# A change to a kernel

A Trainium2 kernel in raw Bass. Each change is traced through the code before it is run; then its result is given, and at the end why.

## The inputs

From the reference program:

~~~python
kernel_name = 'mk_rec_standalone_d1_rec_r8_f56a24'
_drawn_inputs = setup_inputs
def setup_inputs(seed: int=0):
    np.random.seed(seed)
    _w = jnp.asarray
    def _rec_inputs():
        import jax
        import jax.numpy as jnp
        _rk = jax.random.key(seed)
        r_users = jax.random.randint(jax.random.fold_in(_rk, 1), (1024,), 19, 49991, jnp.int32)
        return r_users
    r_users = _rec_inputs()
    def _L0_rec_setup():
        import jax, jax.numpy as jnp
        import numpy as np
        NUM_USERS = 6250
        NUM_ITEMS = 12500
        N_NODES = NUM_USERS + NUM_ITEMS
        NNZ = 250000
        LATENT = 64
        MINI = 16
        N_LAYERS = 3
        BATCH = 1024
        def _propagate(all_emb, rows, cols, vals):
            acc = all_emb
            x = all_emb
            for _ in range(N_LAYERS):
                x = jax.ops.segment_sum(vals[:, None] * x[cols], rows, num_segments=N_NODES)
                acc = acc + x
            return acc / (N_LAYERS + 1)
        def _upsample_nearest(x):
            idx = jnp.arange(LATENT) * MINI // LATENT
            return x[:, idx]
        key = jax.random.key(seed)
        ks = jax.random.split(key, 10)
        return {'emb_user': 0.1 * jax.random.normal(ks[0], (NUM_USERS, LATENT), jnp.float32), 'emb_item': 0.1 * jax.random.normal(ks[1], (NUM_ITEMS, LATENT), jnp.float32), 'bias_user': jnp.zeros((NUM_USERS, 1), jnp.float32), 'bias_item': jnp.zeros((NUM_ITEMS, 1), jnp.float32), 'mm_emb_user': 0.1 * jax.random.normal(ks[2], (NUM_USERS, MINI), jnp.float32), 'mm_emb_item': 0.1 * jax.random.normal(ks[3], (NUM_ITEMS, MINI), jnp.float32), 'graph_vals': jax.random.uniform(ks[4], (NNZ,), jnp.float32) / 32.0, 'users': jax.random.randint(ks[5], (BATCH,), 0, NUM_USERS, jnp.int32), 'graph_rows': jax.random.randint(ks[6], (NNZ,), 0, N_NODES, jnp.int32), 'graph_cols': jax.random.randint(ks[7], (NNZ,), 0, N_NODES, jnp.int32)}
    _L0_rec_all = _L0_rec_setup()
    _L0_rec_in = {k: v for k, v in _L0_rec_all.items() if k in ('emb_user', 'emb_item', 'bias_user', 'bias_item', 'mm_emb_user', 'mm_emb_item', 'graph_vals', 'graph_rows', 'graph_cols')}
    del _L0_rec_all
    return {'r_users': r_users, 'L0_rec_emb_user': _L0_rec_in['emb_user'], 'L0_rec_emb_item': _L0_rec_in['emb_item'], 'L0_rec_bias_user': _L0_rec_in['bias_user'], 'L0_rec_bias_item': _L0_rec_in['bias_item'], 'L0_rec_mm_emb_user': _L0_rec_in['mm_emb_user'], 'L0_rec_mm_emb_item': _L0_rec_in['mm_emb_item'], 'L0_rec_graph_vals': _L0_rec_in['graph_vals'], 'L0_rec_graph_rows': _L0_rec_in['graph_rows'], 'L0_rec_graph_cols': _L0_rec_in['graph_cols']}
def setup_inputs(seed=0):
    import zlib
    import numpy as np
    out = dict(_drawn_inputs(seed))
    spreads = {'L0_rec_bias_user': (0.0, 0.44), 'L0_rec_bias_item': (0.0, 0.1)}
    factors = {'L0_rec_emb_user': 8.0,
     'L0_rec_emb_item': 8.0,
     'L0_rec_mm_emb_user': 8.0,
     'L0_rec_mm_emb_item': 8.0,
     'L0_rec_graph_vals': 8.0}
    for name, (base, spread) in spreads.items():
        noise = np.random.default_rng([zlib.crc32(name.encode()), seed]).standard_normal(out[name].shape)
        drawn = base * np.exp(spread * noise) if base else spread * noise
        out[name] = jnp.asarray(drawn.astype(out[name].dtype))
    for name, factor in factors.items():
        out[name] = (out[name] * factor).astype(out[name].dtype)
    return out
~~~

## The kernel

This version passes the check below. Parts that the changes do not touch are left out, as marked.

~~~python
import itertools
from contextlib import ExitStack
import concourse.bass as bass
from concourse import mybir
FP32 = mybir.dt.float32
BF16 = mybir.dt.bfloat16
I32 = mybir.dt.int32
U16 = mybir.dt.uint16
U8 = mybir.dt.uint8
ALU = mybir.AluOpType
ACT = mybir.ActivationFunctionType
AX = mybir.AxisListType
P = 128
USERS, ITEMS, F, MINI = 6250, 12500, 64, 16
NODES = USERS + ITEMS
NNZ = 250000
BATCH = 1024
LAYERS = 3
TILES = -(-NODES // P)
LOG_N = 18
WIDE = (1 << LOG_N) // P
LOG_WIDE = LOG_N - 7
T = 1960
LAST_E = NNZ - (P - 1) * T
FILL_ROW = 255 * P
LIFT = 24
SENTINEL = -float(1 << 100)
SUPERS = -(-TILES // 2)
BLOCK = 4
CHUNK = P * BLOCK
RUNS = TILES + 2
PAD = BLOCK - 1
PER_SUPER = PAD * (RUNS - 1) + CHUNK - 1
REAL = -(-(NNZ + SUPERS * PER_SUPER) // CHUNK)
DUMMIES = REAL * CHUNK - NNZ
EXTRA = DUMMIES - SUPERS * PER_SUPER
NEVER = 1.0e6
HALF = 64
ROWS_M = 3 * HALF
MWIDE = 16 * ROWS_M
CHUNKS_M = 4 * ROWS_M
SKIP = CHUNKS_M - REAL
CH0 = SKIP // 8 * 8
CHUNKS = CHUNKS_M - CH0
BODIES = CHUNKS // 8
P0 = CH0 // 4
B_FIRST = (2 * HALF * 1024 - DUMMIES) // WIDE
B_EDGE = 2 * HALF * 1024 - DUMMIES - B_FIRST * WIDE
B_LEN = (HALF - B_FIRST) * WIDE
assert CH0 % 4 == 0 and BODIES * 8 == CHUNKS and 0 < B_EDGE < WIDE
PIECE_P = [(P0, HALF, HALF + P0), (HALF, 2 * HALF, 0), (2 * HALF, ROWS_M, 2 * HALF)]
UB = 64
MOST_BLOCKS = (NNZ + SUPERS * (PAD * TILES + PAD)) // BLOCK
UNITS = -(-(MOST_BLOCKS + TILES * UB) // UB)
IU = 8
ITERS = -(-UNITS // IU)
ITERS += ITERS % 2
UNITS = ITERS * IU
UCOLS = -(-UNITS // P)
POSTS = UNITS * UB
ROW = BLOCK * F + BLOCK // 2
HROW = ROW // 2
assert POSTS % P == 0 and (POSTS // P) % 4 == 0
HG = 14
PAIRS = HG // 2
HIST = T // HG
assert HIST * HG == T and HIST % 2 == 0
VALUES = TILES + 1
PASSES = [(k, [j for j in range(k - 1, -1, -1) if j >= 9] if k > LOG_WIDE else [],
           [j for j in range(k - 1, -1, -1) if j < 9 or k <= LOG_WIDE]) for k in range(1, LOG_N + 1)]
WITHIN = {7: 0, 8: 1, 2: 2, 3: 3, 4: 4, 5: 5, 6: 6, 0: 7, 1: 8, 9: 9, 10: 10}
UTILES = -(-USERS // P)
U_LANES = USERS - (UTILES - 1) * P
I_FIRST = UTILES * P - USERS
I_TILES = (NODES // P) - UTILES
I_LAST = NODES - (NODES // P) * P
PIECES = [(UTILES, UTILES + 12), (UTILES + 12, TILES), (0, UTILES)]
TOT_DONE = len(PIECES)
SPLIT = 21
SPLITS = TILES // SPLIT
assert SPLITS * SPLIT == TILES
PARTS = 3
XT = PARTS * F
NB = 500
MT = BATCH // P
def build(nc, users, emb_u, emb_i, bias_u, bias_i, mm_u, mm_i, vals, rows, cols, out):
    lanes_d = nc.dram_tensor("lanes_d", [1, CHUNKS_M * CHUNK], BF16)
    dummies_d = nc.dram_tensor("dummies_d", [1, B_LEN], I32)
    runs_d = nc.dram_tensor("runs_d", [1, CHUNKS_M * P], BF16)
    posts = nc.dram_tensor("posts", [POSTS + CHUNKS * P, ROW], FP32)
    bias_parts = nc.dram_tensor("bias_parts", [3, ITEMS], BF16)
    unit_map = nc.dram_tensor("unit_map", [P, UCOLS], I32)
    user_rows = nc.dram_tensor("user_rows", [P * UTILES, F], FP32)
    out_v = out.rearrange("(p m) n -> p m n", m=MT)
    posts_flat = posts.rearrange("r w -> (r w)")
    with ExitStack() as ctx:
        def sb(name, shape, dt):
            return ctx.enter_context(nc.sbuf_tensor(name, shape, dt))
        def sem(name):
            return ctx.enter_context(nc.semaphore(name))
# ... lines 101 to 127 left out
        def table(a, n, rows_=SUPERS):
            return total[0:rows_, a:a + n]
        W = RUNS + 1
# ... lines 131 to 203 left out
        zeros = sb("zeros", [P, RUNS], FP32)
        nothing = sb("nothing", [P, 512], BF16)
        wide_lane = sb("wide_lane", [P, P, 8], BF16)
        turn_i = sb("turn_i", [P, 8], I32)
# ... lines 208 to 223 left out
        psum = ctx.enter_context(nc.psum_tensor("psum", [P, 8, 512], FP32))
# ... lines 225 to 261 left out
        s_ahead = sem("s_ahead")
        s_lturn = sem("s_lturn")
        s_turned = sem("s_turned")
        s_novals = sem("s_novals")
        s_lanes = sem("s_lanes")
        s_lanesd = sem("s_lanesd")
        s_decoded = sem("s_decoded")
        s_uword = sem("s_uword")
        s_umap = sem("s_umap")
        s_uoff = sem("s_uoff")
        s_x1 = sem("s_x1")
        s_xr = sem("s_xr")
        s_x2 = sem("s_x2")
        s_x3 = sem("s_x3")
        s_taken = sem("s_taken")
        s_clean = sem("s_clean")
        s_idx = [sem(f"s_idx{h}") for h in range(2)]
        s_drow = [sem(f"s_drow{h}") for h in range(2)]
        s_rhot = sem("s_rhot")
        s_found = sem("s_found")
        s_placing = sem("s_placing")
        s_orders = sem("s_orders")
        s_pace = sem("s_pace")
        s_sppace = sem("s_sppace")
        s_ringed = sem("s_ringed")
        s_hots = sem("s_hots")
        s_sent = sem("s_sent")
        s_msg = sem("s_msg")
        s_scat = [sem(f"s_scat{h}") for h in range(2)]
        s_got = [sem(f"s_got{s}") for s in range(2)]
        s_spread = sem("s_spread")
        s_laned = sem("s_laned")
        s_copied = sem("s_copied")
        s_digits = sem("s_digits")
        s_power = sem("s_power")
        s_lows = sem("s_lows")
        s_unit = sem("s_unit")
        s_slots = sem("s_slots")
        s_add = sem("s_add")
        s_tot = sem("s_tot")
        s_who = sem("s_who")
        s_whoidx = sem("s_whoidx")
        s_whobias = sem("s_whobias")
        s_urows = sem("s_urows")
        s_uemb = sem("s_uemb")
        s_ut = sem("s_ut")
        s_stage = sem("s_stage")
        s_it = sem("s_it")
        s_bias = sem("s_bias")
        s_biasp = sem("s_biasp")
        s_biasd = sem("s_biasd")
        s_biast = sem("s_biast")
        s_part1 = sem("s_part1")
        s_rest1 = sem("s_rest1")
        s_part2 = sem("s_part2")
        s_part3 = sem("s_part3")
        s_placed = sem("s_placed")
        s_ustage = sem("s_ustage")
        s_u = sem("s_u")
        s_rate = sem("s_rate")
        s_sig = sem("s_sig")
        s_out = [sem(f"s_out{m}") for m in range(MT)]
        batches = [[(0, UTILES + 4 * n, 4)] for n in range(I_TILES // 4)] + [[(0, UTILES - 1, 1), (1, TILES - 2, 2)]]
        columns = [[(0, I_FIRST + 4 * P * n, 4 * P)] for n in range(I_TILES // 4)] + \
            [[(U_LANES, 0, I_FIRST), (P, ITEMS - I_LAST - P, P + I_LAST)]]
        def piece_of(n):
            return max(k + 1 for k, (a, b) in enumerate(PIECES) for _, t, m in batches[n] if t < b and a < t + m)
        def width(n):
            return sum(k for _, _, k in batches[n]) * P
        def pair(of, bit, way):
            at = WITHIN[bit] if way == 1 or bit < LOG_WIDE else bit - LOG_WIDE
            v = of[:, 0:WIDE].rearrange("p (a w c) -> p a w c", w=2, c=1 << at)
            return [v[:, :, 0, :]], [v[:, :, 1, :]]
        def merged(of, bit, way):
            if way == 2 and bit == 10:
                cuts = ((0, WIDE, WIDE // 2), (WIDE, MWIDE, HALF))
            elif way == 2:
                cuts = ((0, MWIDE, 512 if bit == 9 else 1 << (bit - LOG_WIDE)),)
            else:
                cuts = ((0, MWIDE, 1 << WITHIN[bit]),)
            views = [of[:, a:b].rearrange("p (a w c) -> p a w c", w=2, c=c) for a, b, c in cuts]
            return [v[:, :, 0, :] for v in views], [v[:, :, 1, :] for v in views]
        def group(of, g):
            if g == 2:
                return [of[:, WIDE:MWIDE].rearrange("p (k o s) -> p o k s", o=2, s=HALF)]
            return [of[:, 0:WIDE].rearrange("p (o k s) -> p o k s", o=2, s=P)[:, :, :, g * HALF:(g + 1) * HALF]]
        def by_row(of, p):
            if p == 2 * HALF:
                return of[:, WIDE:MWIDE].rearrange("p (k o s) -> p s o k", o=2, s=HALF)
            s, n = (HALF + P0, HALF - P0) if p == P0 else (0, HALF)
            return of[:, 0:WIDE].rearrange("p (o k s) -> p s o k", o=2, s=P)[:, s:s + n, :, :]
        MSTEPS_HIGH = [16, 15, 14, 13, 12, 11, 10, 9]
        MSTEPS_LOW = [8, 7, 6, 5, 4, 3, 2, 1, 0]
        TURNS = 2 * (LOG_N - LOG_WIDE)
        SORT_STEPS = sum(len(a) + len(b) for _, a, b in PASSES)
        STRETCHES = [(sum(len(b) for k, a, b in PASSES if not a), True)]
        for k, second_way, first_way in PASSES:
            if second_way:
                STRETCHES += [(len(second_way), True), (len(first_way), k < LOG_N)]
        assert sum(n for n, _ in STRETCHES) == SORT_STEPS
        KEY_SORTED = SORT_STEPS + 4 * TURNS
        KEY_M1 = KEY_SORTED + 6
        KEY_HIGH = KEY_M1 + 2 + len(MSTEPS_HIGH)
        KEY_M2 = KEY_HIGH + 6
        KEY_LOW = KEY_M2 + len(MSTEPS_LOW)
        KEY_M3 = KEY_LOW + 6
        LOAD_HIGH = SORT_STEPS + 2 + len(MSTEPS_HIGH)
        LOAD_LOW = LOAD_HIGH + len(MSTEPS_LOW)
# ... lines 370 to 375 left out
        AT_SORTED = (SORT_STEPS + TURNS) % 2
        AT_M1 = 1 - AT_SORTED
        AT_HIGH = (AT_M1 + 1 + len(MSTEPS_HIGH)) % 2
        AT_M2 = 1 - AT_HIGH
        AT_LOW = (AT_M2 + len(MSTEPS_LOW)) % 2
        AT_M3 = 1 - AT_LOW
        AHEADS = SORT_STEPS + 1 + len(MSTEPS_HIGH) + len(MSTEPS_LOW)
        block = ctx.enter_context(nc.Block())
        @block.sync
        def _(sp):
# ... lines 386 to 430 left out
            sp.wait_ge(s_decoded, 1)
            for layer in range(LAYERS):
                done = layer * CHUNKS
                sp.wait_ge(s_x3, (layer + 1) * SPLITS)
                with sp.Fori(0, BODIES) as i:
                    for h in range(2):
                        sp.wait_ge(s_hots, i * 8 + (done + h * 4 + 4))
                        sp.sem_inc(s_sppace, 1)
                        sp.dma_start(idx[h], lanes_d[0:1, bass.ds(i * (8 * CHUNK) + (CH0 + h * 4) * CHUNK, 4 * CHUNK)].broadcast_to([P, 4 * CHUNK])).then_inc(s_idx[h], 16)
                        if layer == 0:
                            sp.wait_ge(s_rhot, i * 2 + (h + 1))
                            sp.sem_inc(s_sppace, 1)
                            sp.dma_start(runs_r[h], runs_d[0:1, bass.ds(i * (8 * P) + (CH0 + h * 4) * P, 4 * P)].broadcast_to([P, 4 * P])).then_inc(s_drow[h], 16)
                for h in range(2):
                    sp.wait_ge(s_scat[h], 64 * BODIES * (layer + 1))
                with sp.Fori(0, ITERS // 2) as i:
                    for s in range(2):
                        sp.wait_ge(s_digits, i * 2 + (layer * ITERS + s + 1))
                        sp.sem_inc(s_sppace, 1)
                        sp.dma_start(got[s], posts_flat[bass.ds(i * (2 * IU * UB * ROW) + s * IU * UB * ROW, IU * UB * ROW)].rearrange(
                            "(u p w) -> p u w", u=IU, w=HROW)).then_inc(s_got[s], 16)
# ... lines 452 to 462 left out
        def _(act):
# ... lines 464 to 469 left out
            def ahead():
                if steps:
                    act.wait_ge(s_load, steps)
                else:
                    act.wait_ge(s_vals, 32)
                    act.wait_ge(s_blank, 4)
                if turns:
                    act.wait_ge(s_lturn, 4 * turns)
                nc.scalar.activation(loads[1 - at][:, 0:WIDE], loads[at][:, 0:WIDE], ACT.Copy).then_inc(s_ahead, 1)
            def mask_of(n):
                act.wait_ge(s_greater, n + 1)
                if n >= 2:
                    act.wait_ge(s_load, n - 1)
                nc.scalar.activation(masks[n % 2].bitcast(FP32), greater[n % 2], ACT.Relu).then_inc(s_mask, 1)
            def bring():
                act.wait_ge(s_load, steps)
                for b in range(4):
                    act.wait_ge(s_turned, 8 * turns + 4 + b + 1)
                    nc.scalar.activation(loads[1 - at][:, b * 512:(b + 1) * 512], psum[:, 4 + b, :],
                                         ACT.Copy).then_inc(s_lturn, 1)
            for count, turn_after in STRETCHES:
                mask_of(steps)
# ... lines 492 to 500 left out
            for b in range(4):
                act.wait_ge(s_turned, TN_M1 + 6 + b + 1)
                nc.scalar.activation(loads[AT_M1][:, b * 512:(b + 1) * 512], psum[:, 6 + b % 2, :], ACT.Copy).then_inc(s_lturn, 1)
            def ahead_m(n, at):
                act.wait_ge(s_load, n)
                nc.scalar.activation(loads[1 - at], loads[at], ACT.Copy).then_inc(s_ahead, 1)
            act.wait_ge(s_novals, 1)
            act.wait_ge(s_lturn, LT_M1)
# ... lines 509 to 512 left out
            for b in range(6):
                act.wait_ge(s_turned, TN_M2 + 6 + b + 1)
                nc.scalar.activation(loads[AT_M2][:, b * 512:(b + 1) * 512], psum[:, 6 + b % 2, :], ACT.Copy).then_inc(s_lturn, 1)
            act.wait_ge(s_lturn, LT_M2)
            for n in range(len(MSTEPS_LOW)):
                ahead_m(LOAD_HIGH + n, (AT_M2 + n) % 2)
            act.wait_ge(s_load, LOAD_LOW)
            for b in range(6):
                act.wait_ge(s_turned, TN_M3 + 6 + b + 1)
                nc.scalar.activation(loads[AT_M3][:, b * 512:(b + 1) * 512], psum[:, 6 + b % 2, :], ACT.Copy).then_inc(s_lturn, 1)
            act.wait_ge(s_decoded, 1)
            act.wait_ge(s_x0, 1)
            act.wait_ge(s_zeroed, 64)
            def cast_one(layer, q):
                a, b = q * SPLIT, (q + 1) * SPLIT
                nc.scalar.activation(xparts[:, a:b, 0, :], new3[:, a:b, :], ACT.Copy).then_inc(s_x1, 1)
            def cast_two(layer, q):
                a, b = q * SPLIT, (q + 1) * SPLIT
                act.wait_ge(s_xr, layer * SPLITS + q + 1)
                nc.scalar.activation(xparts[:, a:b, 1, :], rest[q % 2], ACT.Copy).then_inc(s_x2, 1)
            for layer in range(LAYERS):
                done = layer * CHUNKS
                if layer:
                    act.wait_ge(s_add, layer * ITERS + 2)
                cast_one(layer, 0)
                for q in range(SPLITS):
                    if q + 1 < SPLITS:
                        cast_one(layer, q + 1)
                    cast_two(layer, q)
                with act.Fori(0, BODIES) as i:
                    for n in range(8):
                        h, c = n // 4, n % 4
                        if c == 0:
                            act.wait_ge(s_ringed, i * 2 + (layer * BODIES * 2 + h + 1))
                        act.wait_ge(s_sent, i * 8 + (done + n + 5))
                        for b in range(BLOCK):
                            of = msg[:, n, b // 2 * HROW + b % 2 * F:b // 2 * HROW + b % 2 * F + F]
                            last = nc.scalar.activation(of, psum[:, n, b * F:(b + 1) * F], ACT.Copy,
                                                        scale=vring[:, h, c * BLOCK + b:c * BLOCK + b + 1])
                        last.then_inc(s_msg, 1)
                with act.Fori(0, ITERS // 2) as i:
                    for s in range(2):
                        it = layer * ITERS + s
                        act.wait_ge(s_got[s], i * 16 + (layer * ITERS // 2 + 1) * 16)
                        act.wait_ge(s_unit, i * 2 + (it + 1))
                        nc.scalar.activation(lanes_c[s], lanes_t[s], ACT.Copy).then_inc(s_laned, 1)
                        nc.scalar.activation(high[s], got_high[s], ACT.Copy).then_inc(s_copied, 1)
                        for k, scale in enumerate((2.0 ** -15, 2.0 ** -23)):
                            last = nc.scalar.activation(digits[s][:, k, :].rearrange("p (u w) -> p u w", u=IU), got_byte[s][k],
                                                        ACT.Copy, scale=scale)
                        last.then_inc(s_digits, 1)
            def stage(n):
                act.wait_ge(s_tot, TOT_DONE - len(PIECES) + piece_of(n))
                if n >= 2:
                    act.wait_ge(s_it, n - 1)
                for q, t, k in batches[n]:
                    last = nc.scalar.activation(
                        istage[:, n % 2, q:q + k, :, :],
                        total[:, t * F:(t + k) * F].rearrange("p (t o f) -> p t o f", t=k, o=1).broadcast_to([P, k, 2, F]),
                        ACT.Copy, scale=1.0 / (LAYERS + 1))
                last.then_inc(s_stage, 1)
            def second(n):
                act.wait_ge(s_rest1, n + 1)
                w = width(n)
                if n >= 2:
                    act.wait_ge(s_placed, n - 1)
                nc.scalar.activation(part2[:, n % 2, 0:w], rest1[:, n % 2, 0:w], ACT.Copy).then_inc(s_part2, 1)
            stage(0)
            stage(1)
            for n in range(len(batches)):
                act.wait_ge(s_it, n + 1)
                for c, a, w in columns[n]:
                    last = nc.scalar.activation(items_12[:, a:a + w], psum[:, n % 2, c:c + w], ACT.Copy)
                last.then_inc(s_part1, 1)
                if n >= 1:
                    second(n - 1)
                if n + 2 < len(batches):
                    stage(n + 2)
            second(len(batches) - 1)
            act.wait_ge(s_uemb, 16 * MT)
            nc.scalar.activation(ustage, who_emb.rearrange("p m (o f) -> p m o f", o=1).broadcast_to([P, MT, 2, F]),
                                 ACT.Copy, scale=1.0 / (LAYERS + 1)).then_inc(s_ustage, 1)
            act.wait_ge(s_whobias, 16 * MT)
            act.sem_inc(s_sig, MT)
            def rate(j, first):
                for m in range(MT):
                    act.wait_ge(s_rate, j * MT + (m + 1))
                    if not first:
                        act.wait_ge(s_out[m], j * 16)
                    nc.scalar.activation(rated[:, m, :], psum[:, m, 0:NB], ACT.Sigmoid,
                                         bias=who_bias[:, m:m + 1]).then_inc(s_sig, 1)
            rate(0, True)
            with act.Fori(1, ITEMS // NB) as j:
                rate(j, False)
        @block.gpsimd
        def _(pool):
# ... lines 609 to 619 left out
            def greater_of(j, way):
                low, high = pair(keys[at], j, way)
                if steps:
                    pool.wait_ge(s_key, steps + 4 * turns)
                if steps >= 2:
                    pool.wait_ge(s_mask, steps - 1)
                nc.gpsimd.tensor_tensor(greater[steps % 2].rearrange("p (a c) -> p a c", c=low[0].shape[2]), low[0], high[0],
                                        ALU.subtract).then_inc(s_greater, 1)
# ... lines 628 to 641 left out
            pool.wait_ge(s_zeroed, 64)
            for layer in range(LAYERS):
                done = layer * CHUNKS
                pool.wait_ge(s_taken, (layer + 1) * SPLITS)
                pool.wait_ge(s_x3, (layer + 1) * SPLITS)
                pool.memset(new[:, :], 0.0).then_inc(s_clean, 1)
                with pool.Fori(0, BODIES) as i:
                    for n in range(8):
                        h, c = n // 4, n % 4
                        pool.wait_ge(s_msg, i * 8 + (done + n + 9))
                        pool.sem_inc(s_pace, 1)
                        pool.indirect_dma_start(
                            out=posts[:, :], out_offset=bass.IndirectOffsetOnAxis(ap=dring[:, h, c:c + 1], axis=0),
# ... lines 655 to 666 left out
        def _(dve):
            chain = [0]
            def link(ins):
                chain[0] += 1
                ins.then_inc(s_dve, 1)
                dve.wait_ge(s_dve, chain[0])
# ... lines 673 to 678 left out
            nc.vector.memset(zeros[:, :], 0.0)
            nc.vector.memset(nothing[:, :], 0.0)
            nc.vector.memset(xparts[:, TILES, :, :], 0.0)
            nc.vector.memset(edge_i, (SUPERS << 23) | ((RUNS - 1) << 15))
            link(nc.vector.memset(ones_f[:, :], 1.0))
            dve.wait_ge(s_const, 9)
            dve.sem_inc(s_blank, 1)
            nc.vector.tensor_copy(lane_f[:, 0:1], lane_i[:, :])
            nc.vector.tensor_copy(iota_r[:, :], iota_i[:, :])
# ... lines 688 to 714 left out
            def hot_group(i, s, first):
                if not first:
                    dve.wait_ge(s_hotused, i * 2 + (s - 1))
                of = [b[:, bass.ds(i * (2 * HG) + s * HG, HG)].rearrange("p (g o c) -> p g o c", o=1, c=2) for b in (col_b, row_b)]
                split = SUPERS * HG
                for x, a, n in ((0, 0, SUPERS), (1, split, VALUES)):
                    last = nc.vector.tensor_tensor(hots[s][:, a:a + n * HG].rearrange("p (g v c) -> p g v c", g=PAIRS, c=2),
                                                   of[x].broadcast_to([P, PAIRS, n, 2]),
                                                   value_no[:, 0:n, :].rearrange("p (o v) c -> p o v c", o=1).broadcast_to([P, PAIRS, n, 2]),
                                                   ALU.is_equal)
                last.then_inc(s_hot, 1)
            for s in range(2):
                hot_group(0, s, True)
            with dve.Fori(1, HIST // 2) as i:
                for s in range(2):
# ... lines 730 to 756 left out
            link(nc.vector.tensor_copy(each, each_i))
            dve.sem_inc(s_sums, 1)
            dve.wait_ge(s_above, 1)
            link(nc.vector.tensor_scalar(cum, cum, above, None, ALU.add))
# ... lines 761 to 789 left out
            link(nc.vector.scalar_tensor_tensor(delta[:, 1:TILES + 1], start[:, 1:TILES + 1], -1.0 / BLOCK, blocks[:, 0:TILES], ALU.mult, ALU.add))
            dve.sem_inc(s_delta, 1)
            link(nc.vector.memset(dflat, 0.0))
            dve.wait_ge(s_dturn, 1)
# ... lines 794 to 858 left out
            def short_runs(v):
                if len(v.shape) > 3 or v.shape[2] < 512:
                    return v
                if v.shape[1] > 1:
                    return v.rearrange("p a (x c) -> p x a c", c=256)
                return v.rearrange("p a (y x c) -> p x (a y) c", y=2, c=256)
            def follow(n, aheads, low_v, high_v, low_vto, high_vto, mask):
                dve.wait_ge(s_mask, n + 1)
                dve.wait_ge(s_ahead, aheads)
                for v, to, m in zip(high_v, low_vto, mask):
                    nc.vector.copy_predicated(short_runs(to), short_runs(m), short_runs(v))
                for v, to, m in zip(low_v, high_vto, mask):
                    last = nc.vector.copy_predicated(short_runs(to), short_runs(m), short_runs(v))
                last.then_inc(s_load, 1)
            def order_keys(n, keyed, low, high, low_to, high_to):
                if n:
                    dve.wait_ge(s_key, keyed)
                    dve.wait_ge(s_greater, n)
                nc.vector.tensor_tensor(low_to[0], low[0], high[0], ALU.min)
                nc.vector.tensor_tensor(high_to[0], low[0], high[0], ALU.max).then_inc(s_key, 1)
            late_step = []
            def carry():
                for n, j, way, frm in late_step:
                    low, high = pair(loads[frm], j, way)
                    mask = [masks[n % 2].rearrange("p (a c) -> p a c", c=low[0].shape[2])]
                    follow(n, n + 1, low, high, *pair(loads[1 - frm], j, way), mask)
                late_step.clear()
            def step(j, way):
                order_keys(steps, steps + 4 * turns, *pair(keys[at], j, way), *pair(keys[1 - at], j, way))
                carry()
                late_step.append((steps, j, way, at))
            def bring():
                for b in range(4):
                    dve.wait_ge(s_turned, 8 * turns + b + 1)
                    nc.vector.tensor_copy(keys[1 - at][:, b * 512:(b + 1) * 512], psum[:, 4 + b, :]).then_inc(s_key, 1)
            dve.wait_ge(s_vals, 32)
            for k, second_way, first_way in PASSES:
# ... lines 896 to 908 left out
                else:
                    dve.sem_inc(s_flipped, 1)
                for j in first_way:
                    step(j, 1)
# ... lines 913 to 931 left out
            mask = [mmasks[n % 2][:, 0:16 * HALF].rearrange("p (o k s) -> p o k s", o=2, s=HALF)]
            compare(n, KEY_M1 + 1, group(keys[a], 0), group(keys[b], 2), group(keys[b], 0), group(keys[b], 2), mask, True)
            dve.wait_ge(s_mask, n + 1)
            dve.wait_ge(s_load, n)
# ... lines 936 to 938 left out
            def merge(n, j, way, keyed, at):
                low, high = merged(keys[at], j, way)
                at_m = itertools.accumulate([0] + [v.shape[1] * v.shape[2] for v in low])
                mask = [mmasks[n % 2][:, a:a + v.shape[1] * v.shape[2]].rearrange("p (a c) -> p a c", c=v.shape[2])
                        for a, v in zip(at_m, low)]
                compare(n, keyed, low, high, *merged(keys[1 - at], j, way), mask)
                follow(n, n, *merged(loads[at], j, way), *merged(loads[1 - at], j, way), mask)
# ... lines 946 to 955 left out
            link(nc.vector.tensor_scalar(bits_m, keys[AT_LOW].bitcast(I32), 7, 255, ALU.logical_shift_right, ALU.bitwise_and))
            nc.vector.tensor_copy(lanes_b, bits_m)
            link(nc.vector.tensor_scalar(bits_r, keys[AT_LOW].bitcast(I32).rearrange("p (c b l) -> p c b l", b=BLOCK, l=P)[:, :, 0, :],
                                         15, 255, ALU.logical_shift_right, ALU.bitwise_and))
            nc.vector.tensor_copy(runs_b.rearrange("p (c l) -> p c l", l=P), bits_r).then_inc(s_lanes, 1)
            for b in range(6):
                dve.wait_ge(s_turned, TN_M3 + b + 1)
                nc.vector.tensor_copy(keys[AT_M3][:, b * 512:(b + 1) * 512], psum[:, 6 + b % 2, :]).then_inc(s_key, 1)
            dve.wait_ge(s_key, KEY_M3)
            dve.wait_ge(s_lturn, LT_M3)
            dve.wait_ge(s_lanes, 1)
            key_i, other_i = keys[AT_M3].bitcast(I32), keys[1 - AT_M3].bitcast(I32)
            link(nc.vector.tensor_scalar(bits_m, key_i, P - 1, None, ALU.bitwise_and))
            link(nc.vector.tensor_scalar(other_i, key_i, 23, 255, ALU.logical_shift_right, ALU.bitwise_and))
            flat_v, flat_l = (of[:, :, :].rearrange("p c b -> p (c b)") for of in (vals_m, lanes_m))
            for p, e, s in PIECE_P:
                to = slice((p - P0) * 16, (e - P0) * 16)
                of_rows = "p (s o k) -> p s o k"
                nc.vector.tensor_copy(flat_v[:, to].rearrange(of_rows, o=2, k=8), by_row(loads[AT_M3], p))
                nc.vector.tensor_copy(flat_l[:, to].rearrange(of_rows, o=2, k=8), by_row(bits_m, p))
                to = slice((p - P0) * 4, (e - P0) * 4)
                firsts = slice(0, 8, 4)
                last = nc.vector.tensor_copy(order_m[0:1, to].rearrange(of_rows, o=2, k=2), by_row(other_i, p)[0:1, :, :, firsts])
            link(last)
            link(nc.vector.tensor_scalar(order_m[0:1, :], order_m[0:1, :], 1.0, 0.0, ALU.subtract, ALU.max))
            link(nc.vector.tensor_scalar(order_m[0:1, :], order_m[0:1, :], float(SUPERS - 1), None, ALU.min))
            nc.vector.tensor_scalar(super_x[:, :], order_m[0:1, :], float(2 * XT), None, ALU.mult)
            link(nc.vector.tensor_scalar(super_d, order_m[0:1, :], float(2 * PARTS), None, ALU.mult))
            dve.wait_ge(s_orders, 1)
            nc.vector.tensor_scalar(order_m, order_i, rank_f[:, 0:1], None, ALU.add)
            nc.vector.memset(xparts[:, TILES, :, :], 0.0).then_inc(s_decoded, 1)
            dve.wait_ge(s_uoff, 16)
            dve.sem_inc(s_hots, 8)
            dve.sem_inc(s_rhot, 2)
            dve.sem_inc(s_found, 2)
            dve.sem_inc(s_sent, 4)
            dve.sem_inc(s_msg, 8)
            dve.sem_inc(s_unit, 2)
            dve.sem_inc(s_add, 2)
            dve.sem_inc(s_digits, 2)
            offs = unit_off[:, :].rearrange("o (i u) -> o i u", u=IU)
            nc.vector.tensor_copy(first_off[:, :].rearrange("o (i u) -> o i u", u=1), offs[:, :, 0:1])
            nc.vector.tensor_tensor(slot_off[:, :].rearrange("o (i u) -> o i u", u=IU), offs,
                                    offs[:, :, 0:1].broadcast_to([1, P * UCOLS // IU, IU]), ALU.subtract).then_inc(s_slots, 1)
            dve.wait_ge(s_slots, 1)
            def keep_rest(layer, q):
                a, b = q * SPLIT, (q + 1) * SPLIT
                dve.wait_ge(s_x1, layer * SPLITS + q + 1)
                if q >= 2:
                    dve.wait_ge(s_x3, layer * SPLITS + q - 1)
                nc.vector.tensor_tensor(rest[q % 2], new3[:, a:b, :], xparts[:, a:b, 0, :], ALU.subtract).then_inc(s_xr, 1)
                if layer == 0:
                    nc.vector.tensor_copy(total3[:, a:b, :], new3[:, a:b, :]).then_inc(s_taken, 1)
                else:
                    nc.vector.tensor_tensor(total3[:, a:b, :], total3[:, a:b, :], new3[:, a:b, :], ALU.add).then_inc(s_taken, 1)
            def third_part(layer, q):
                a, b = q * SPLIT, (q + 1) * SPLIT
                dve.wait_ge(s_x2, layer * SPLITS + q + 1)
                dve.wait_ge(s_xr, layer * SPLITS + q + 1)
                nc.vector.tensor_tensor(xparts[:, a:b, 2, :], rest[q % 2], xparts[:, a:b, 1, :], ALU.subtract).then_inc(s_x3, 1)
            for layer in range(LAYERS):
                done = layer * CHUNKS
                dve.wait_ge(s_lanesd, 128)
                keep_rest(layer, 0)
                for q in range(SPLITS):
                    if q + 1 < SPLITS:
                        keep_rest(layer, q + 1)
                    third_part(layer, q)
                dve.wait_ge(s_x3, (layer + 1) * SPLITS)
                def send(i, first):
                    for h in range(2):
                        _, at_x = nc.values_load_multi_w_load_instructions(
                            super_x[0:1, bass.ds(i * 8 + h * 4, 4)], engines=(mybir.EngineType.DVE,), min_val=0,
                            max_val=(SUPERS - 1) * 2 * XT, skip_runtime_bounds_check_because="the chip clamps each above")
                        for c in range(4):
                            n = h * 4 + c
                            dve.wait_ge(s_sent, i * 8 + (done + n + 1))
                            nc.vector.tensor_copy(xt[c], xflat[:, bass.ds(at_x[c], 2 * XT)])
                            if c == 0:
# ... lines 1035 to 1061 left out
                if layer == 0:
                    send(0, True)
                with dve.Fori(0 if layer else 1, BODIES) as i:
                    send(i, False)
                dve.wait_ge(s_clean, layer + 1)
                def prepare(i, s):
                    it = layer * ITERS + s
                    dve.wait_ge(s_laned, i * 2 + (it + 1))
                    dve.wait_ge(s_copied, i * 2 + (it + 1))
                    nc.vector.tensor_scalar(power[s].bitcast(U16), high[s].rearrange("p u w -> p (u w)").bitcast(U16), 0xFF80, None,
                                            ALU.bitwise_and).then_inc(s_power, 1)
                    for q in range(2):
                        nc.vector.tensor_tensor(spread[s][:, q, :, :].rearrange("p l (u e) -> p l u e", e=2),
                                                lanes_c[s][:, 4 * q:4 * q + 4, :].rearrange("p (o u) e -> p o u e", o=1).broadcast_to([P, P, 4, 2]),
                                                wide_lane[:, :, :].rearrange("p l (u e) -> p l u e", e=2), ALU.is_equal).then_inc(s_spread, 1)
                    dve.wait_ge(s_power, i * 2 + (it + 1))
                    dve.wait_ge(s_digits, i * 2 + (it + 3))
                    nc.vector.tensor_tensor(lows[s], digits[s], power[s].rearrange("p (o e) -> p o e", o=1).broadcast_to([P, 2, IU * 2 * F]),
                                            ALU.mult).then_inc(s_lows, 1)
                def add(i, s, at_t):
                    it = layer * ITERS + s
                    dve.wait_ge(s_unit, i * 2 + (it + 3))
                    dve.wait_ge(s_add, i * 2 + (it + 2))
                    tiles = new[:, bass.ds(at_t, IU * F)]
                    nc.vector.tensor_tensor(tiles, tiles, psum[:, s % 2, :], ALU.add).then_inc(s_add, 1)
                def tiles_at(first, n):
                    return nc.values_load_multi_w_load_instructions(
                        first_off[0:1, bass.ds(first, n)], engines=(mybir.EngineType.DVE,), min_val=0,
                        max_val=(TILES - 1) * F, skip_runtime_bounds_check_because="the chip clamps each to (TILES - 1) * F above")[1]
                prepare(0, 0)
                prepare(0, 1)
                add(0, 0, tiles_at(0, 1)[0])
                with dve.Fori(1, ITERS // 2) as i:
                    at_t = tiles_at(i * 2 - 1, 2)
                    prepare(i, 0)
                    add(i, -1, at_t[0])
                    prepare(i, 1)
                    add(i, 0, at_t[1])
                add(ITERS // 2, -1, tiles_at(ITERS - 1, 1)[0])
            dve.wait_ge(s_add, LAYERS * ITERS + 2)
            for a, b in PIECES:
                nc.vector.tensor_tensor(total[:, a * F:b * F], total[:, a * F:b * F], new[:, a * F:b * F],
# ... lines 1104 to 1106 left out
            def third(n):
                dve.wait_ge(s_part2, n + 1)
                for c, a, w in columns[n]:
                    nc.vector.tensor_copy(items_12[F:P, a:a + w], part2[F:P, n % 2, c:c + w])
                    last = nc.vector.tensor_tensor(items_33[:, a:a + w], rest1[:, n % 2, c:c + w],
                                                   part2[:, n % 2, c:c + w], ALU.subtract)
                last.then_inc(s_part3, 1)
                dve.wait_ge(s_part3, n + 1)
                for c, a, w in columns[n]:
                    last = nc.vector.tensor_copy(items_3b[0:F, a:a + w], items_33[0:F, a:a + w])
                last.then_inc(s_placed, 1)
# ... lines 1118 to 1136 left out
        def _(pe):
            pe.wait_ge(s_ready, 1)
            pe.matmul(joint, ones_f[:, 0:SUPERS], zeros[:, 0:TILES], start=True, stop=True, skip_group_check=True)
            split = SUPERS * HG
            with pe.Fori(0, HIST // 2) as i:
                for s in range(2):
# ... lines 1143 to 1145 left out
                    for c in range(HG):
                        last = pe.matmul(joint, by_super[:, c // 2, :, c % 2], by_tile[:, c // 2, 0:TILES, c % 2],
                                         start=False, stop=True, skip_group_check=True)
                    last.then_inc(s_hotused, 1)
            pe.wait_ge(s_sums, 1)
            pe.matmul(above, earlier[0:SUPERS, :], incl[:, TILES - 1:TILES], start=True, stop=True).then_inc(s_above, 1)
            pe.wait_ge(s_blocks, 1)
            pe.matmul(ahead_p, earlier[0:SUPERS, :], blocks[:, 0:TILES], start=True, stop=True)
            pe.matmul(per_tile, ones_f[0:SUPERS, :], blocks[:, 0:TILES], start=True, stop=True).then_inc(s_perrow, 1)
            pe.wait_ge(s_delta, 1)
            pe.transpose(dturn[0], delta[:, 0:P], ident[0:SUPERS, 0:SUPERS])
# ... lines 1157 to 1183 left out
            def room(b, key_from, keyed, load_from):
                if b >= 2:
                    if b - 2 < keyed:
                        pe.wait_ge(s_key, key_from + b - 1)
                    else:
                        pe.wait_ge(s_lturn, load_from + b - 2 - keyed + 1)
            def flat_turn(of, b, q):
                n = 4 * b + q
                return of[:, n * P:(n + 1) * P]
            pe.wait_ge(s_key, KEY_SORTED)
            pe.wait_ge(s_bkeys, 1)
            for b in range(10):
                room(b, KEY_SORTED, 6, 4 * TURNS)
                if b == 6:
                    pe.wait_ge(s_load, SORT_STEPS)
                    pe.wait_ge(s_lturn, 4 * TURNS)
                for q in range(4):
                    if b < 4:
                        of = flat_turn(keys[AT_SORTED], b, q)
                    elif b < 6:
                        of = flat_turn(b_keys, b - 4, q)
                    else:
                        of = flat_turn(loads[AT_SORTED], b - 6, q)
                    last = pe.transpose(psum[:, 6 + b % 2, q * P:(q + 1) * P], of, ident[:, :])
                last.then_inc(s_turned, 1)
            pe.wait_ge(s_key, KEY_HIGH)
            for b in range(12):
                room(b, KEY_HIGH, 6, LT_M1)
                if b == 6:
                    pe.wait_ge(s_load, LOAD_HIGH)
                for q in range(4):
                    last = pe.transpose(psum[:, 6 + b % 2, q * P:(q + 1) * P],
                                        flat_turn((keys if b < 6 else loads)[AT_HIGH], b % 6, q), ident[:, :])
                last.then_inc(s_turned, 1)
            pe.wait_ge(s_key, KEY_LOW)
            for b in range(12):
                room(b, KEY_LOW, 6, LT_M2)
                if b == 6:
                    pe.wait_ge(s_load, LOAD_LOW)
                for q in range(4):
                    last = pe.transpose(psum[:, 6 + b % 2, q * P:(q + 1) * P],
                                        flat_turn((keys if b < 6 else loads)[AT_LOW], b % 6, q), ident[:, :])
                last.then_inc(s_turned, 1)
            for layer in range(LAYERS):
                done = layer * CHUNKS
                if layer:
                    pe.wait_ge(s_add, layer * ITERS + 2)
                else:
                    pe.wait_ge(s_lturn, LT_M3)
                    pe.wait_ge(s_decoded, 1)
                with pe.Fori(0, BODIES) as i:
                    for n in range(8):
                        c = n % 4
                        if layer == 0 and c == 0:
                            h = n // 4
                            _, at_d = nc.values_load_multi_w_load_instructions(
                                super_d[0:1, bass.ds(i * 8 + h * 4, 4)], engines=(mybir.EngineType.PE,), min_val=0,
                                max_val=(SUPERS - 1) * 2 * PARTS, skip_runtime_bounds_check_because="the chip clamps each above")
                            pe.wait_ge(s_rhot, i * 2 + (h + 3))
                            pe.wait_ge(s_found, i * 2 + (h + 1))
                        pe.wait_ge(s_hots, i * 8 + (done + n + 9))
                        pe.wait_ge(s_msg, i * 8 + (done + n + 1))
                        if layer == 0 and c == 0:
                            for m in range(4):
                                for k in range(2):
                                    pe.matmul(psum[:, n, 256 + m * PARTS:256 + (m + 1) * PARTS], rhot[h][:, k, m * P:(m + 1) * P],
                                              dflat[:, bass.ds(at_d[m] + k * PARTS, PARTS)], start=(k == 0), stop=(k == 1))
                        for b in range(BLOCK):
                            for k in range(2):
                                for x in range(PARTS):
                                    last = pe.matmul(psum[:, n, b * F:(b + 1) * F], hot[c][:, k, b * P:(b + 1) * P],
                                                     xt[c][:, (k * PARTS + x) * F:(k * PARTS + x + 1) * F],
                                                     start=(k == 0 and x == 0), stop=(k == 1 and x == PARTS - 1))
                        last.then_inc(s_sent, 1)
                pe.wait_ge(s_msg, done + CHUNKS + 8)
                with pe.Fori(0, ITERS // 2) as i:
                    for s in range(2):
                        it = layer * ITERS + s
                        _, at_u = nc.values_load_multi_w_load_instructions(
                            slot_off[0:1, bass.ds(i * (2 * IU) + s * IU, IU)], engines=(mybir.EngineType.PE,), min_val=0,
                            max_val=(IU - 1) * F, skip_runtime_bounds_check_because="each tile has a unit, so that IU units in a row meet at most IU tiles")
                        pe.wait_ge(s_add, i * 2 + (it + 1))
                        pe.matmul(psum[:, s, :], nothing[:, 0:P], nothing[:, :], start=True, stop=True, skip_group_check=True)
                        for u in range(IU):
                            if u % 4 == 0:
                                pe.wait_ge(s_spread, i * 4 + (it * 2 + u // 4 + 1))
                            for e in range(2):
                                pe.matmul(psum[:, s, bass.ds(at_u[u], F)], spread[s][:, u // 4, :, u % 4 * 2 + e],
                                                 high[s][:, u, e * F:(e + 1) * F], start=False, stop=True, skip_group_check=True)
                        pe.wait_ge(s_lows, i * 2 + (it + 1))
                        for u in range(IU):
                            for e in range(2):
                                for k in range(2):
                                    last = pe.matmul(psum[:, s, bass.ds(at_u[u], F)], spread[s][:, u // 4, :, u % 4 * 2 + e],
                                                     lows[s][:, k, (2 * u + e) * F:(2 * u + e + 1) * F], start=False, stop=True, skip_group_check=True)
                        last.then_inc(s_unit, 1)
            for n in range(len(batches)):
                pe.wait_ge(s_stage, n + 1)
                if n >= 2:
                    pe.wait_ge(s_rest1, n - 1)
                for q in range(width(n) // P):
                    last = pe.transpose(psum[:, n % 2, q * P:(q + 1) * P],
                                        istage[:, n % 2, q, :, :].rearrange("p o f -> p (o f)"), ident[:, :])
                last.then_inc(s_it, 1)
            pe.wait_ge(s_ustage, 1)
            for m in range(MT):
                last = pe.transpose(psum[:, 2 + m // 4, m % 4 * P:(m % 4 + 1) * P],
                                    ustage[:, m, :, :].rearrange("p o f -> p (o f)"), ident[:, :])
            last.then_inc(s_ut, 1)
            pe.wait_ge(s_placed, len(batches))
            pe.wait_ge(s_u, 1)
            pe.wait_ge(s_biast, 16)
            with pe.Fori(0, ITEMS // NB) as j:
                cols_j = bass.ds(j * NB, NB)
                for m in range(MT):
                    pe.wait_ge(s_sig, j * MT + (m + 1))
                    of, rows_m = psum[:, m, 0:NB], slice(m * P, (m + 1) * P)
                    pe.matmul(of, u1[:, rows_m], items_12[:, cols_j], start=True, stop=False)
                    pe.matmul(of, u2[:, rows_m], items_12[:, cols_j], start=False, stop=False)
                    pe.matmul(of, u3[:, rows_m], items_12[:, cols_j], start=False, stop=False)
                    pe.matmul(of, u12[:, rows_m], items_33[:, cols_j], start=False, stop=False)
                    pe.matmul(of, u3b[0:F + 3, rows_m], items_3b[0:F + 3, cols_j], start=False, stop=True).then_inc(s_rate, 1)
_INS = ["r_users", "L0_rec_emb_user", "L0_rec_emb_item", "L0_rec_bias_user", "L0_rec_bias_item",
        "L0_rec_mm_emb_user", "L0_rec_mm_emb_item", "L0_rec_graph_vals", "L0_rec_graph_rows",
        "L0_rec_graph_cols"]
def kernel(**inputs):
    import numpy as _np
    import concourse.bacc as _bacc
    from concourse import mybir as _mybir
    from concourse.bass_utils import run_bass_kernel_spmd as _run
    nc = _bacc.Bacc("TRN2", target_bir_lowering=False, num_devices=1)
    arrays, args = {}, []
    for name in _INS:
        a = _np.ascontiguousarray(inputs[name])
        if name == "L0_rec_bias_item":
            a = a.reshape(-1)
        arrays[name] = a
        args.append(nc.dram_tensor(name, a.shape, _mybir.dt.from_np(a.dtype), kind="ExternalInput").ap())
    args.append(nc.dram_tensor("out", (BATCH, ITEMS), _mybir.dt.float32, kind="ExternalOutput").ap())
# ... lines 1323 to 1326 left out
~~~

## The check

Each version is built for the chip and then run in the instruction-level simulator with its race detector on. The run must end, and the outputs must be finite and agree with the reference within bounds. A version can fail by a data race, a semaphore race, a deadlock, NaN or inf, wrong values, a read of memory that it has not written, or a refusal by the build. The simulator fills memory that was never written with NaN and refuses most reads of bytes that still belong to an earlier tile.

## Change 1, to the kernel above

~~~diff
--- before.py
+++ after.py
@@ -298,6 +298,8 @@
         s_unit = sem("s_unit")
         s_slots = sem("s_slots")
         s_add = sem("s_add")
+        s_marked = sem("s_marked")
+        s_emptied = sem("s_emptied")
         s_tot = sem("s_tot")
         s_who = sem("s_who")
         s_whoidx = sem("s_whoidx")
@@ -550,12 +552,15 @@
                             last = nc.scalar.activation(of, psum[:, n, b * F:(b + 1) * F], ACT.Copy,
                                                         scale=vring[:, h, c * BLOCK + b:c * BLOCK + b + 1])
                         last.then_inc(s_msg, 1)
+                act.wait_ge(s_marked, layer + 1)
                 with act.Fori(0, ITERS // 2) as i:
                     for s in range(2):
                         it = layer * ITERS + s
                         act.wait_ge(s_got[s], i * 16 + (layer * ITERS // 2 + 1) * 16)
                         act.wait_ge(s_unit, i * 2 + (it + 1))
                         nc.scalar.activation(lanes_c[s], lanes_t[s], ACT.Copy).then_inc(s_laned, 1)
+                        act.wait_ge(s_add, i * 2 + (it + 2))
+                        nc.scalar.activation(psum[:, 1 - s, :], nothing[:, :], ACT.Copy).then_inc(s_emptied, 1)
                         nc.scalar.activation(high[s], got_high[s], ACT.Copy).then_inc(s_copied, 1)
                         for k, scale in enumerate((2.0 ** -15, 2.0 ** -23)):
                             last = nc.scalar.activation(digits[s][:, k, :].rearrange("p (u w) -> p u w", u=IU), got_byte[s][k],
@@ -992,6 +997,7 @@
             dve.sem_inc(s_msg, 8)
             dve.sem_inc(s_unit, 2)
             dve.sem_inc(s_add, 2)
+            dve.sem_inc(s_emptied, 1)
             dve.sem_inc(s_digits, 2)
             offs = unit_off[:, :].rearrange("o (i u) -> o i u", u=IU)
             nc.vector.tensor_copy(first_off[:, :].rearrange("o (i u) -> o i u", u=1), offs[:, :, 0:1])
@@ -1228,6 +1234,7 @@
                 done = layer * CHUNKS
                 if layer:
                     pe.wait_ge(s_add, layer * ITERS + 2)
+                    pe.wait_ge(s_emptied, layer * ITERS + 1)
                 else:
                     pe.wait_ge(s_lturn, LT_M3)
                     pe.wait_ge(s_decoded, 1)
@@ -1256,14 +1263,16 @@
                                                      start=(k == 0 and x == 0), stop=(k == 1 and x == PARTS - 1))
                         last.then_inc(s_sent, 1)
                 pe.wait_ge(s_msg, done + CHUNKS + 8)
+                for s in range(2):
+                    last = pe.matmul(psum[:, s, :], nothing[:, 0:P], nothing[:, :], start=True, stop=True, skip_group_check=True)
+                last.then_inc(s_marked, 1)
                 with pe.Fori(0, ITERS // 2) as i:
                     for s in range(2):
                         it = layer * ITERS + s
                         _, at_u = nc.values_load_multi_w_load_instructions(
                             slot_off[0:1, bass.ds(i * (2 * IU) + s * IU, IU)], engines=(mybir.EngineType.PE,), min_val=0,
                             max_val=(IU - 1) * F, skip_runtime_bounds_check_because="each tile has a unit, so that IU units in a row meet at most IU tiles")
-                        pe.wait_ge(s_add, i * 2 + (it + 1))
-                        pe.matmul(psum[:, s, :], nothing[:, 0:P], nothing[:, :], start=True, stop=True, skip_group_check=True)
+                        pe.wait_ge(s_emptied, i * 2 + (it + 1))
                         for u in range(IU):
                             if u % 4 == 0:
                                 pe.wait_ge(s_spread, i * 4 + (it * 2 + u // 4 + 1))
@@ -1277,6 +1286,7 @@
                                     last = pe.matmul(psum[:, s, bass.ds(at_u[u], F)], spread[s][:, u // 4, :, u % 4 * 2 + e],
                                                      lows[s][:, k, (2 * u + e) * F:(2 * u + e + 1) * F], start=False, stop=True, skip_group_check=True)
                         last.then_inc(s_unit, 1)
+            pe.wait_ge(s_emptied, LAYERS * ITERS + 1)
             for n in range(len(batches)):
                 pe.wait_ge(s_stage, n + 1)
                 if n >= 2:
~~~

### Trace

1. The hunks in order:
 - Semaphores `s_marked` and `s_emptied` are new.
 - ACT waits on `s_marked` before its unit loop. Inside the loop, between the `lanes_c[s]` copy and the `high[s]` copy, it waits on `s_add` and writes `psum[:, 1 - s, :]` from `nothing`, incrementing `s_emptied`.
 - DVE preloads `s_emptied` with 1.
 - PE waits on `s_emptied` at the head of layers 1 and 2.
 - PE writes zeros to banks 0 and 1 once per layer and increments `s_marked`. In the unit loop it loses the `s_add` wait and the per-unit zero matmul, and gains an `s_emptied` wait.
 - PE waits for `LAYERS * ITERS + 1` on `s_emptied` before the transposes.

2. Legality of the new operands. `nothing` is `[P, 512]` BF16 in SBUF, set by `nc.vector.memset(nothing[:, :], 0.0)`. The output is 512 FP32 columns, one whole bank. The Trainium skill's PSUM page lets ScalarE write 4-byte dtypes there. The memset is ordered early, by the chain through `s_blank` and the later key and load waits. Nothing is refused here.

3. Does accumulation still start from zero? The marker matmul has `start=True` over all 128 partitions and 512 columns, so it writes zeros and sets every written-bit of the bank. The unit matmuls all have `start=False`. The skill's PSUM page says ScalarE writes neither set nor clear the bits, so later matmuls add onto the zeros ACT wrote. Values are sound on this point. The chunk matmuls of the next layer clear bits in banks 0 and 1, but the marker runs again after them.

4. Bank ownership, with g = `i*2 + it`, the unit number over all layers. ITERS is even, so g has parity s. ACT's wait `s_add >= g+2`, with preload 2, means g adds are complete, that is adds 0 to g-1. Bank `1 - s` was last read by add g-1, so the zeroing follows that read. PE's unit g waits `s_emptied >= g+1`; with preload 1 that means zeroings 0 to g-1 are done, and zeroing g-1 covers the bank of parity g.
 - g=0: the preload lets it through, and bank 0 holds the marker's zeros.
 - g=1: zeroing 0 of bank 1 is needed.
 - A middle g=10: zeroing 9 of bank 0 follows add 9's wait, hence adds up to 9; add 8 was bank 0's last reader.
 This corrects the sentence above. Zeroing g runs at parity s and clears the bank of parity g-1, whose last reader is add g-1. Zeroing 9 has s=1, so it clears bank 0, last read by add 8. Both statements agree, since add 8 has parity 0 and is within adds 0 to 8, which is what `s_add >= 11` requires. No conflict on the bank.

5. The marker against its neighbours. PE first passes `pe.wait_ge(s_msg, done + CHUNKS + 8)`, so ACT has finished reading all chunk banks. ACT's first zeroing waits `s_marked >= layer + 1`, and the increment sits on the second of the two in-order marker matmuls. That pair is ordered. While zeroing 0 writes bank 1, unit 0 writes bank 0. These are different banks.

6. Semaphore preload order. `dve.sem_inc(s_emptied, 1)` is on DVE before all `send` work. ACT's first increment needs `s_marked`, which needs all of the layer's `s_sent` and `s_msg` progress and therefore DVE's hot tiles from after the preload. The wait for 1 cannot be met by ACT's increment in place of DVE's.

7. Does the new ACT wait sit before something DVE needs ahead of the awaited add? DVE's order in layer 0 is `prepare(0, 0)`, `prepare(0, 1)`, `add(0, 0, tiles_at(0, 1)[0])`. The values are:
 - `s_add` starts at 2 from `dve.sem_inc(s_add, 2)`.
 - ACT g=0: `s_unit >= 1` is met. `lanes_c[0]` is copied and `s_laned` = 1. `s_add >= 2` is met. Bank 1 is zeroed and `s_emptied` = 2. `high[0]` is copied and `s_copied` = 1. The digits follow.
 - DVE `prepare(0, 0)`: `s_laned >= 1` and `s_copied >= 1` are met. `s_digits >= 3` is met by preload 2 plus one. It runs through `s_lows` = 1.
 - PE unit 0: `s_emptied >= 1`, `s_spread` 1 and 2, and `s_lows >= 1` are met. `s_unit` = 3.
 - ACT g=1: `s_got[1]` arrives and `s_unit >= 2` is met. `lanes_c[1]` is copied and `s_laned` = 2. Then `act.wait_ge(s_add, i * 2 + (it + 2))` with i=0, it=1 asks for 3.
 - DVE `prepare(0, 1)`: `s_laned >= 2` is met. `dve.wait_ge(s_copied, i * 2 + (it + 1))` asks for 2.
 `s_copied` = 2 comes only from the `high[1]` copy, which stands after ACT's blocked wait. `s_add` = 3 comes only from `add(0, 0)`, which stands after DVE's blocked wait.

8. Is there another increment that opens this cycle? The printed preloads cover `s_add` by 2 and do not touch `s_copied`. The only printed `s_copied` increment is on the `high[s]` activation, and the only printed post-preload `s_add` increment is in `add`. PE cannot help, since unit 1 needs `s_spread >= 3`, which `prepare(0, 1)` produces after its waits. The hidden part of `send` precedes this phase. Before the change ACT reached the `high[1]` copy with only `s_got` and `s_unit >= 2`, so the cycle is new.

9. The same shape in steady state. In DVE's loop, `prepare(i, 0)` for unit 2 precedes `add(i, -1, ...)` for unit 1, while ACT at g=2 would ask `s_add >= 4`, which includes add 1, before `s_copied` = 3. The circular wait would recur at every unit, so it does not depend on timing.

10. Remaining places. The layer-head wait `s_emptied >= layer*ITERS + 1` and the final `LAYERS*ITERS + 1` match the counts exactly (preload 1 plus one per unit), but are never reached.

11. Weighing. Bank order, written-bits and semaphore preload all hold. The circular wait between ACT's `s_add >= 3` and DVE's `s_copied >= 2` is certain on every schedule in layer 0's second unit, and nothing faulty is met before it. The forecast is that the run stops with ACT, DVE, PE and then SP waiting for ever.

Verdict before the run: it deadlocks (chance of passing: 3 in 100).

### Result

The version deadlocked.

~~~text
DeadlockException: Deadlock detected!
simulate(): machine quiescent with 12 timeline(s) still parked — deadlock:
  Core 0: ACT waits for DVE, DVE waits for ACT.
  The program has branches, so an instruction said to be still to come may never run.
  Core 0: ACT is stuck at I-1677 (Activation, kernel.py:563): s_add (Sem172) is 2 and must be >= 3. DVE I-5411 (TensorTensor, kernel.py:1092) would add 1, but comes 8 instructions after I-5400, where DVE is stuck; 11 more instructions would add to it.
  Core 0: DVE is stuck at I-5400 (TensorScalarPtr, kernel.py:1077): s_copied (Sem166) is 1 and must be >= 2. ACT I-1668 (Activation, kernel.py:564) adds 1 on each pass of its loop, and ACT is stuck in that loop at I-1677; 5 more instructions would add to it.
  Core 0: PL is stuck at I-2818 (EventSemaphore, just before kernel.py:652)
~~~

## Trying a fix

Steps 7 to 9 found it: ACT at I-1677 needs `s_add` 3, while DVE at I-5400 needs `s_copied` 2. The repair moves the zeroing behind the `s_digits` increment, so `prepare` can finish and reach the awaited `add`.

~~~diff
--- before.py
+++ after.py
@@ -560,6 +560,4 @@
                         act.wait_ge(s_unit, i * 2 + (it + 1))
                         nc.scalar.activation(lanes_c[s], lanes_t[s], ACT.Copy).then_inc(s_laned, 1)
-                        act.wait_ge(s_add, i * 2 + (it + 2))
-                        nc.scalar.activation(psum[:, 1 - s, :], nothing[:, :], ACT.Copy).then_inc(s_emptied, 1)
                         nc.scalar.activation(high[s], got_high[s], ACT.Copy).then_inc(s_copied, 1)
                         for k, scale in enumerate((2.0 ** -15, 2.0 ** -23)):
@@ -567,4 +565,6 @@
                                                         ACT.Copy, scale=scale)
                         last.then_inc(s_digits, 1)
+                        act.wait_ge(s_add, i * 2 + (it + 2))
+                        nc.scalar.activation(psum[:, 1 - s, :], nothing[:, :], ACT.Copy).then_inc(s_emptied, 1)
             def stage(n):
                 act.wait_ge(s_tot, TOT_DONE - len(PIECES) + piece_of(n))
~~~

At unit g, ACT now supplies all that `prepare` for g needs before it waits for add g-1, which DVE runs next. Unit g-1 needs only zeroing g-2, so no circle remains. Zeroing g still follows add g-1 and precedes unit g+1, and the counts per layer are unchanged. The remaining risk is a later fault that the stop hid: how the retained written-bits behave under ACT's writes, or a race in a later layer. Chance of passing: 88 in 100.

The patched version passed the check.

The pass confirms that the circle is gone in all three layers, and that the zeroed banks hold up in the simulator; the patched version was not run on a chip. The patch cures the fault and keeps the change whole. Like the change before it, it gives up an overlap of the original kernel: ACT's copies for unit g+1 now wait for add g-1. Of "needs only zeroing g-2": unit g-1 also waits on `s_spread` and `s_lows`.

## Why change 1 failed

The deciding rule comes from the code and the message: two in-order streams each wait for an increment that stands later in the other. Before the change ACT's unit loop had no wait on `s_add`; PE waited on it instead, for one less, so within a layer ACT's copies for unit g never stood behind add g-1. The Trainium skill's debugging page lists unsatisfiable semaphore waits as a cause of hangs, so a chip would hang at the same place (not run).

The trace in hindsight. The forecast of a deadlock was right. Step 7 decided it, and step 8 found no other printed source of either increment.

Step 4 says "zeroing 9 of bank 0 follows add 9's wait, hence adds up to 9". `s_add >= 11` less the preload of 2 is 9 adds, numbers 0 to 8; the end of the same step gives that. The two statements that the step compares agree on bank 0's last reader, but not on the adds that the wait covers.

Step 9 says the wait "would recur at every unit". The first unit of each layer is free of it: at `it` = `layer * ITERS` ACT asks for `layer * ITERS + 2`, which the earlier layers' adds and the preload supply. It would recur at the others.

The pass of the patched version agrees with the closures in steps 3 to 6 and with the counts in step 10; the failing run stopped too early to test them in full.

To carry over. When a wait is added to an engine's stream, list the increments that stand after it there. Then check, in a loop from the first trip that the preload does not cover, whether the engine that must supply the awaited increment first waits for one of them, itself or through another engine, as software-pipelined `prepare` before `add` does here.
